# A change to a kernel

A Trainium2 kernel in raw Bass. Each change is traced through the code before it is run; then its result is given, and at the end why.

## The inputs

From the reference program:

~~~python
kernel_name = 'mk_seq_postln_d1_jaxref_r4_00c25b'
~~~

The reference program's inputs, by name, type and shape:

~~~text
L0_attn_hidden_states: float32 [8, 1024, 256]
L0_attn_Wq: float32 [256, 256]
L0_attn_bq: float32 [256]
L0_attn_Wk: float32 [256, 256]
L0_attn_bk: float32 [256]
L0_attn_Wv: float32 [256, 256]
L0_attn_bv: float32 [256]
L0_attn_Wo: float32 [256, 256]
L0_attn_bo: float32 [256]
L0_attn_gru_const: float32 [1, 16, 1, 1]
L0_attn_gru_W: float32 [8, 16]
L0_attn_gru_b: float32 [8]
L0_attn_rel_embed: float32 [80, 16]
L0_ffn_Wr: float32 [8, 256]
L0_ffn_W1: float32 [8, 256, 1024]
L0_ffn_b1: float32 [8, 1024]
L0_ffn_W2: float32 [8, 1024, 256]
L0_ffn_b2: float32 [8, 256]
L0_ffn_fw1: float32 [256, 1024]
L0_ffn_fb1: float32 [1024]
L0_ffn_fw2: float32 [1024, 256]
L0_ffn_fb2: float32 [256]
~~~

## The kernel

This version passes the check below. Parts that the changes do not touch are left out, as marked.

~~~python
import math
from contextlib import ExitStack
import numpy as np
import concourse.bass as bass
from concourse import mybir
P = 128
F32 = mybir.dt.float32
BF16 = mybir.dt.bfloat16
I32 = mybir.dt.int32
U32 = mybir.dt.uint32
ALU = mybir.AluOpType
ACT = mybir.ActivationFunctionType
AX = mybir.AxisListType
B, N, E = 8, 1024, 256
H, D = 16, 16
T = B * N
EC = E // P
HQ = 4
NI = N // P
NB, MAXD = 80, 200
NEG, POS = NB // 2 - 1, NB - 1
EPS = 1e-5
NE, TOPK, HID = 8, 2, 1024
CAP = max(int(1.25 * (T * TOPK / NE)), 4)
TT = T // P
RT = 256
SLOTS = NE * CAP
SPARE = SLOTS + T
ROWS = SPARE + RT
HC = HID // P
XW = E + 4
NETS = NE + 1
NTILE = (T * TOPK + NETS * (RT - 1)) // RT
FILL = 7
PIECES_Q = (0, 0, 1, 0, 2, 1)
PIECES_K = (0, 1, 0, 2, 0, 1)
def buckets(rel):
# ... lines 38 to 42 left out
    return (rel > 0) * nb + np.where(a < nb // 2, a, big)
REACH = int(max(r for r in range(N) if buckets(np.array(-r)) != NEG)) + 1
BAND = 2 * REACH + P - 2
LINE = BAND + P - 1
LO = REACH - 1
assert LO < 2 * P and BAND - LO < 3 * P
def shape_constants():
    v = (np.arange(LINE) - LO - (P - 1))[::-1]
    c = {"c_onehot": (np.arange(NB)[:, None] == buckets(v)[None, :]).astype(np.float32)}
    hd, hj = np.arange(P) // D, np.arange(P) // NI
    c["c_mask_hj"] = np.stack([(hd[:, None] + 8 * k == hj[None, :]) for k in range(EC)]).astype(np.float32)
    c["c_mask_h"] = np.stack([(hd[:, None] + 8 * k == np.arange(H)[None, :]) for k in range(EC)]).astype(np.float32)
    j, i = (np.arange(P) % NI)[:, None], np.arange(NI)[None, :]
    c["c_far"] = np.stack([j - i <= -2, j - i >= 2]).astype(np.float32)
    ind = np.zeros((32, N), np.float32)
# ... lines 58 to 63 stand in the diff
    c["c_token"] = (np.arange(TT)[None, :] * P + np.arange(P)[:, None]).astype(np.float32)
    c["c_tile"] = np.broadcast_to(np.arange(NTILE, dtype=np.float32), (P, NTILE))
    c["c_level"] = np.broadcast_to(np.arange(T // RT, dtype=np.float32) * RT, (P, T // RT))
    c["c_first"] = np.broadcast_to(np.arange(NETS, dtype=np.float32) * CAP, (P, NETS))
    c["c_step"] = np.broadcast_to(np.array([CAP] * NE + [T], np.float32), (P, NETS))
    fill = np.zeros((P, 2, XW), np.float32)
    fill[:, :, XW - 1] = T + np.arange(2)[None, :] * P + np.arange(P)[:, None]
    c["c_fill"] = fill.reshape(P, 2 * XW)
    c["c_before"] = (np.arange(P)[:, None] < np.arange(P)[None, :]).astype(np.float32)
    return c
def layer(nc, a, out):
    es = ExitStack()
    def dram(name, shape, dt):
        return nc.dram_tensor(name, shape, dt, kind="Internal").ap()
    line_d = dram("line_d", [H, LINE], F32)
    slab_d = dram("slab_d", [P, H, BAND], F32)
    q_d = dram("q_d", [3, B, E, N], BF16)
    k_d = dram("k_d", [3, B, E, N], BF16)
# ... lines 82 to 87 stand in the diff
    with es:
        def sem(name):
            return es.enter_context(nc.semaphore(name))
        def keep(name, shape, dt=F32):
            return es.enter_context(nc.sbuf_tensor(name, shape, dt))
        ident = keep("ident", [P, P])
# ... lines 94 to 100 stand in the diff
        merge(nc, a, ot_d, xg_d, acc_d, filled, ident, net_f, net_i, row_i)
        ffn(nc, a, xg_d, acc_d, ident, net_f, net_i, row_i)
        combine(nc, a, acc_d, out)
def project(nc, a, line_d, slab_d, fill, ident, q_d, k_d, far_d, v_d, gate_d):
    HT = N // 2
    NU = 4
    NS = NU + 1
    STORES = NS + 1
    with ExitStack() as es:
        def sb(name, shape, dt=F32):
            return es.enter_context(nc.sbuf_tensor(name, shape, dt))
        def sem(name):
            return es.enter_context(nc.semaphore(name))
# ... lines 114 to 116 left out
        falling = sb("falling", [P, H, BAND])
        slab = sb("slab", [P, H, BAND])
        ends = sb("ends", [P, 2, H])
        far_ends = sb("far_ends", [P, 2])
        far_mask = sb("far_mask", [P, 2, NI])
        far_t = sb("far_t", [P, NI])
        far_c = sb("far_c", [P, NI])
# ... lines 124 to 144 left out
        vt = sb("vt", [P, 2, 4, H, 2 * D])
# ... lines 146 to 149 left out
        pu = es.enter_context(nc.psum_tensor("pu", [P, 4, 512], F32))
        pv = es.enter_context(nc.psum_tensor("pv", [P, 2, 2, E], F32))
        pg = es.enter_context(nc.psum_tensor("pg", [P, 4, 2, H], F32))
# ... lines 153 to 174 left out
        def _(sp):
# ... lines 176 to 182 left out
            def store(b, s):
                t0 = s * HT
                sp.wait_ge(low_done, (2 * b + s + 1) * NS)
                for u in range(NU):
                    rows = slice((u % 2) * P, (u % 2 + 1) * P)
                    sp.dma_start((q_d, k_d)[u // 2][:, bass.ds(b, 1), rows, t0:t0 + HT].rearrange("s o p n -> p (s o) n"), parts[:, s, u]).then_inc(stored[s], 16)
                sp.dma_start(far_d[:, bass.ds(b, 1), :, t0:t0 + HT].rearrange("s o p n -> p (s o) n"), parts[:, s, NU]).then_inc(stored[s], 16)
                sp.wait_ge(v_read, (2 * b + s + 1) * 4)
                sp.dma_start(v_d[bass.ds(b * N + t0, HT), :].rearrange("(k p) n -> p k n", p=P),
                             vt[:, s].rearrange("p k h d -> p k (h d)")).then_inc(stored[s], 16)
                sp.wait_ge(slab_ready, 2 * (2 * b + s + 1))
                sp.dma_start(slab_d[:, bass.ds(2 * b + s, 1), :], slab[:, bass.ds(2 * b + s, 1), :]).then_inc(slab_stored, 16)
                if s == 1:
                    sp.wait_ge(gtok_done, 2 * b + 2)
                    sp.dma_start(gate_d[bass.ds(b, 1)].rearrange("o p n -> p (o n)"), gtok[:].rearrange("p a i h -> p (a i h)")).then_inc(g_stored, 16)
# ... lines 198 to 219 left out
        def _(pool):
# ... lines 221 to 228 left out
        def _(pe):
# ... lines 230 to 235 left out
            with pe.Fori(0, B) as b:
                for s in range(2):
                    h = 2 * b + s
                    pe.wait_ge(x_loaded[s], 16 * (b + 1))
                    for u in range(NU + 2):
# ... lines 241 to 247 left out
                        for c in range(EC):
                            mm = pe.matmul(pu[:, u % 4, :], w[:, c, :], xt[:, s, c, :], start=c == 0, stop=c == EC - 1)
                        mm.then_inc(unit_done, 1)
                    pe.wait_ge(v_read, 4 * h)
                    for t in range(4):
                        for c in range(EC):
                            mm = pe.matmul(pv[:, t // 2, t % 2, :], xt[:, s, c, t * P:(t + 1) * P], w_v[:, c, :], start=c == 0, stop=c == EC - 1)
# ... lines 255 to 257 left out
                    for t in range(4):
                        for c in range(EC):
                            mm = pe.matmul(pg[:, t].rearrange("p g h -> p (g h)"), xt[:, s, c, t * P:(t + 1) * P],
# ... lines 261 to 263 left out
        def _(act):
            act.wait_ge(loaded, 16 * len(weights))
            act.wait_ge(gates_set, 1)
            with act.Fori(0, B) as b:
                for s in range(2):
# ... lines 269 to 273 left out
                    for u in range(NU):
                        act.wait_ge(qk_full, h * NU + u + 1)
                        act.activation(parts[:, s, u, 0, :], full[:, u, :], ACT.Copy).then_inc(high_done, 1)
# ... lines 277 to 280 left out
                    for g in range(2):
                        act.wait_ge(unit_done, h * (NU + 2) + NU + g + 1)
                        act.activation(sig[:, g, :], pu[:, g, :], ACT.Sigmoid, bias=gate_bs[:, g:g + 1]).then_inc(sig_done, 1)
                    act.wait_ge(gl_done[s], b + 1)
                    act.wait_ge(g_step, 2 * h)
                    for g in range(2):
                        act.activation(gsig[:, g], pg[:, :, g, :], ACT.Sigmoid, bias=gate_bs[:, g:g + 1]).then_inc(gl_read, 1)
                    act.wait_ge(far_full, h + 1)
                    act.activation(parts[:, s, NU, 0, :], full[:, NU, :], ACT.Copy).then_inc(high_done, 1)
                    middle(NU)
        @block.vector
        def _(dve):
# ... lines 293 to 296 left out
            dve.tensor_reduce(wsum[:], gw[:], AX.X, ALU.add).then_inc(summed, 1)
# ... lines 298 to 302 left out
            dve.tensor_scalar(far_t[:], far_mask[:, 0, :], far_ends[:, 0:1], None, ALU.mult).then_inc(far_part, 1)
            dve.wait_ge(far_part, 1)
            dve.scalar_tensor_tensor(out=far_c[:], in0=far_mask[:, 1, :], scalar=far_ends[:, 1:2], in1=far_t[:],
                                     op0=ALU.mult, op1=ALU.add).then_inc(gates_set, 1)
# ... lines 307 to 309 left out
            for b in range(B):
                for s in range(2):
                    h = 2 * b + s
                    def rest_of(u):
                        dve.wait_ge(high_done, h * NS + u + 1)
                        dve.tensor_tensor(rest[:, u, :], full[:, u, :], parts[:, s, u, 0, :], ALU.subtract).then_inc(rest_done, 1)
                    dve.wait_ge(low_done, h * NS)
                    for u in range(NU):
                        dve.wait_ge(unit_done, h * (NU + 2) + u + 1)
                        scale = 1.0 / math.sqrt(D) if u < 2 else 1.0
                        dve.tensor_scalar(full[:, u, :], pu[:, u, :], b_qk[:, u // 2, u % 2:u % 2 + 1], scale, ALU.add, ALU.mult).then_inc(qk_full, 1)
                        if u > 0:
                            rest_of(u - 1)
                    rest_of(NU - 1)
                    dve.wait_ge(stored[s], 16 * STORES * b)
                    for t in range(4):
                        dve.wait_ge(v_done, 2 * h + t // 2 + 1)
                        dve.tensor_tensor(vt[:, s, t, :, 0:D], pv[:, t // 2, t % 2, :].rearrange("p (h d) -> p h d", d=D),
                                          b_v[:].rearrange("p (h d) -> p h d", d=D), ALU.add).then_inc(v_read, 1)
                    dve.wait_ge(sig_done, 2 * h + 2)
                    dve.tensor_scalar(gmix[:], sig[:, 1, :], gc_hj[:, 0:1], -1.0, ALU.mult, ALU.add).then_inc(mix_step, 1)
                    dve.wait_ge(mix_step, 2 * h + 1)
                    dve.tensor_tensor(gout[:], sig[:, 0, :], gmix[:], ALU.mult).then_inc(mix_step, 1)
                    dve.wait_ge(mix_step, 2 * h + 2)
                    for i in range(4):
                        ins = dve.tensor_scalar(full[:, NU, i * P:(i + 1) * P], gout[:, i * P:(i + 1) * P], 2.0,
                                                far_c[:, 4 * s + i:4 * s + i + 1], ALU.add, ALU.mult)
                    ins.then_inc(far_full, 1)
                    dve.wait_ge(gl_read, 2 * h + 2)
                    dve.tensor_tensor(gt1[:], gsig[:, 1], gc_h[:].rearrange("p (o h) -> p o h", o=1).to_broadcast([P, 4, H]), ALU.mult).then_inc(g_step, 1)
                    dve.wait_ge(g_step, 2 * h + 1)
                    dve.scalar_tensor_tensor(out=gt2[:], in0=gt1[:], scalar=-1.0, in1=gsig[:, 0], op0=ALU.add, op1=ALU.mult).then_inc(g_step, 1)
# ... lines 342 to 344 left out
                    for i in range(4):
                        ins = dve.tensor_scalar(gtok[:, :, 4 * s + i, :], gt2[:, i, :].rearrange("p (a h) -> p a h", h=4), 2.0, None, ALU.add)
                    ins.then_inc(gtok_done, 1)
                    rest_of(NU)
                    dve.wait_ge(slab_loaded, 16 * H)
                    dve.tensor_copy(slab[:, h, :], falling[:, h, ::-1]).then_inc(slab_turned, 1)
                    dve.wait_ge(slab_turned, h + 1)
                    for n, (lo, hi) in enumerate(((0, LO - P), (LO + 2 * P, BAND))):
# ... lines 353 to 613 stand in the diff
    TC, NB = 4, 3
    NCH = TT // TC
    PT = max(PARTS)
    ENDS = [sum(PARTS[:q + 1]) for q in range(len(PARTS))]
    TOP = [t + 7 for t in ENDS]
    SLOTS_N = TOP[-1] + NETS + 2
    LAST = len(PARTS) - 1
    with ExitStack() as es:
        def sb(name, shape, dt=F32):
            return es.enter_context(nc.sbuf_tensor("m_" + name, shape, dt))
        def sem(name):
            return es.enter_context(nc.semaphore("m_" + name))
        w_o = sb("w_o", [P, HQ, E])
        w_r = sb("w_r", [P, EC, NE])
        otl = sb("otl", [P, NB, HQ, TC * P])
        xr = sb("xr", [P, NB, TC, E])
        x1s = sb("x1s", [P, TT, XW])
# ... lines 631 to 637 left out
        lz, pr, oh1, oh2, tmp, taken, sel = (sb("r_" + n, [P, PT, NE]) for n in ("lz", "pr", "oh1", "oh2", "tmp", "taken", "sel"))
# ... lines 639 to 646 left out
        at = sb("at", [P, NETS])
# ... lines 648 to 650 left out
        level = sb("level", [P, T // RT])
        region = sb("region", [P, NETS])
        more = sb("more", [P, NETS, T // RT])
# ... lines 654 to 659 left out
        before = sb("before", [P, P])
        all1 = sb("all1", [P, P])
        slot_s = sb("slot_s", [P, TT, TOPK], U32)
        py = es.enter_context(nc.psum_tensor("m_py", [P, 3, 512], F32))
        px = es.enter_context(nc.psum_tensor("m_px", [P, 2, 512], F32))
        pl = es.enter_context(nc.psum_tensor("m_pl", [P, 2, 512], F32))
        pp = es.enter_context(nc.psum_tensor("m_pp", [P, 512], F32))
        loaded, w_zero = sem("loaded"), sem("w_zero")
        in_ready = [sem(f"in_ready{k}") for k in range(NB)]
# ... lines 669 to 671 left out
        step, shifted, exped, elig_done, counted, top_done, slots_done = (
            sem(n) for n in ("step", "shifted", "exped", "elig_done", "counted", "top_done", "slots_done"))
# ... lines 674 to 679 left out
        LOADS = len(consts) + 5
# ... lines 681 to 685 left out
        def _(sp):
# ... lines 687 to 704 left out
        def _(pool):
# ... lines 706 to 720 left out
        def _(pe):
# ... lines 722 to 726 left out
            def project_out(n):
# ... lines 728 to 732 left out
                for g in range(HQ):
                    mm = pe.matmul(py[:, n % 3, 0:E], otl[:, c % NB, g, t * P:(t + 1) * P], w_o[:, g, :], start=g == 0, stop=g == HQ - 1)
                mm.then_inc(y_done, 1)
            def turn(n):
                pe.wait_ge(x1_done, n + 1)
                if n >= 2:
                    pe.wait_ge(turned_out, n - 1)
                for k in range(EC):
                    mm = pe.transpose(px[:, n % 2, k * P:(k + 1) * P], x1s[:, n, k * P:(k + 1) * P], ident[:])
                mm.then_inc(turned, 1)
            def score(n):
# ... lines 744 to 747 left out
                for k in range(EC):
                    mm = pe.matmul(pl[:, q % 2, (n - begin(q)) * NE:(n - begin(q) + 1) * NE], x1t[:, n % 2, k * P:(k + 1) * P], w_r[:, k, :],
# ... lines 750 to 919 left out
def ffn(nc, a, xg_d, acc_d, ident, net_f, net_i, row_i):
    NROW = 4
    NX = 4
    KB = RT // P
    with ExitStack() as es:
        def sb(name, shape, dt=F32):
            return es.enter_context(nc.sbuf_tensor("f_" + name, shape, dt))
        def sem(name):
            return es.enter_context(nc.semaphore("f_" + name))
# ... lines 929 to 936 left out
        part = sb("part", [P, KB])
        wgt = sb("wgt", [P, NROW, KB])
        ids = sb("ids", [P, NROW, KB], U32)
        px = es.enter_context(nc.psum_tensor("f_px", [P, EC, 512], F32))
        ph = es.enter_context(nc.psum_tensor("f_ph", [P, 4, 512], F32))
        py = es.enter_context(nc.psum_tensor("f_py", [P, KB, 512], F32))
# ... lines 943 to 973 left out
            def turn(t):
                n = t % NX
                pe.wait_ge(x_in[n], (t // NX + 1) * 16)
                if t >= 1:
                    pe.wait_ge(out0, t)
                    pe.wait_ge(out1, t)
                for c in range(EC):
                    for k in range(KB):
                        mm = pe.transpose(px[:, c, k * P:(k + 1) * P], xin[:, n, k, c * P:(c + 1) * P], ident[:])
                mm.then_inc(turned, 1)
# ... lines 984 to 1089 left out
        def sb(name, shape, dt=F32):
            return es.enter_context(nc.sbuf_tensor("c_" + name, shape, dt))
        def sem(name):
            return es.enter_context(nc.semaphore("c_" + name))
        NBUF, G = 4, 4
        NG = TT // G
# ... lines 1096 to 1121 left out
            def store(g):
                act.wait_ge(res_done, (g + 1) * G)
                act.dma_start(rows(out, g), res[:, g % NBUF]).then_inc(stored[g % NBUF], 16)
# ... lines 1125 to 1193 left out
~~~

## The check

Each version is built for the chip and then run in the instruction-level simulator with its race detector on. The run must end, and the outputs must be finite and agree with the reference within bounds. A version can fail by a data race, a semaphore race, a deadlock, NaN or inf, wrong values, a read of memory that it has not written, or a refusal by the build. The simulator fills memory that was never written with NaN and refuses most reads of bytes that still belong to an earlier tile.

## Change 1, to the kernel above

~~~diff
--- before.py
+++ after.py
@@ -58,6 +58,7 @@
     for s in range(3):
         for b in range(NI):
             ind[8 * s + b, b * P:(b + 1) * P] = 1
+    ind[24:27] = 1
     c["c_ind"] = ind
     c["c_ident"] = np.eye(P, dtype=np.float32)
     c["c_order"] = np.broadcast_to(np.arange(NE, dtype=np.float32) - NE, (P, NE))
@@ -82,6 +83,8 @@
     far_d = dram("far_d", [3, B, P, N], BF16)
     v_d = dram("v_d", [T, 2 * E], F32)
     gate_d = dram("gate_d", [B, P, P], F32)
+    neg_d = dram("neg_d", [2, 3, 16, P], BF16)
+    rc_d = dram("rc_d", [2, 4, N // 2], F32)
     ot_d = dram("ot_d", [HQ, B, P, N], F32)
     xg_d = dram("xg_d", [ROWS, XW], F32)
     acc_d = dram("acc_d", [T + RT, E], F32)
@@ -94,7 +97,7 @@
         fill = keep("fill", [P, 2 * XW])
         filled = sem("filled")
         project(nc, a, line_d, slab_d, fill, ident, q_d, k_d, far_d, v_d, gate_d)
-        attend(nc, a, q_d, k_d, far_d, v_d, gate_d, slab_d, ot_d, ident, xg_d, acc_d, fill, filled)
+        attend(nc, a, q_d, k_d, far_d, v_d, gate_d, slab_d, neg_d, rc_d, ot_d, ident, xg_d, acc_d, fill, filled)
         net_f = keep("net_f", [P, NTILE])
         net_i = keep("net_i", [P, NTILE], I32)
         row_i = keep("row_i", [P, NTILE], I32)
@@ -353,261 +356,375 @@
                         dve.tensor_scalar(slab[:, h, lo:hi], slab[:, h, lo:hi], ends[:, n, h:h + 1], None, ALU.subtract).then_inc(slab_ready, 1)
 SIDE = (NI - 1) * P - LO
 WIDE = SIDE + N + LO
+NU = HQ * B
+NR = 16
+NH = 2 * NU
+NX = NH * NR
+NEAR_A = (((0, 1), (0, 1), (0, 1, 2), (1, 2, 3)), ((4, 5, 6), (4, 5, 6), (4, 5), (5, 6)))
+NEAR_B = (((2,), (2, 3), (3, 4), (5, 4)), ((2, 3), (7, 3), (6, 7), (7,)))
+NEAR_AV = (((1, 0, 4), (2, 0, 2), (2, 2, 2), (0, 0, 3), (3, 1, 3), (4, 2, 2), (5, 3, 1)),
+           ((6, 0, 4), (5, 0, 2), (5, 2, 2), (7, 1, 3), (4, 0, 3), (3, 0, 2), (2, 0, 1)))
+FAR = ((((6, 0, 4),), ((7, 0, 4),), ((5, 0, 3), (3, 0, 1)), ((4, 0, 2), (0, 3, 1))),
+       (((1, 0, 4),), ((0, 0, 4),), ((2, 1, 3), (4, 3, 1)), ((3, 2, 2), (7, 0, 1))))
+NF = 4 * len(FAR[0])
+FAR_AV = (((0, 6, 0, 2, 0), (0, 6, 2, 2, 2), (1, 7, 0, 2, 0), (1, 7, 2, 2, 2), (2, 5, 0, 3, 0), (2, 3, 0, 1, 3), (3, 4, 0, 2, 0), (3, 0, 3, 1, 2)),
+          ((0, 1, 0, 2, 0), (0, 1, 2, 2, 2), (1, 0, 0, 2, 0), (1, 0, 2, 2, 2), (2, 2, 1, 3, 0), (2, 4, 3, 1, 3), (3, 3, 2, 2, 0), (3, 7, 0, 1, 2)))
+NEAR_N = len(NEAR_AV[0])
+AV_N = NEAR_N + len(FAR_AV[0])
+FAR_AT, AV_AT, RAW_AT, INV_AT, END_AT = 6, 10, 25, 29, 35
+assert REACH <= 2 * P and NF == NR and AV_N < NR
 def window(i):
     return SIDE - (i * P - LO)
-def attend(nc, a, q_d, k_d, far_d, v_d, gate_d, slab_d, ot_d, ident, xg_d, acc_d, fill, filled):
-    R = NI * 4
-    STEPS = 4
-    BODIES = B // STEPS
+def place(s, j, c):
+    if s == 0:
+        return 4 * j + c if j < 4 else 14 + c if j == 4 else 3
+    return 4 * (j - 4) + c if j >= 4 else 16 + c if j == 3 else 3
+def attend(nc, a, q_d, k_d, far_d, v_d, gate_d, slab_d, neg_d, rc_d, ot_d, ident, xg_d, acc_d, fill, filled):
+    NG, NFB = 2, 3
     with ExitStack() as es:
         def sb(name, shape, dt=F32):
             return es.enter_context(nc.sbuf_tensor(name, shape, dt))
         def sem(name):
-            return es.enter_context(nc.semaphore(name))
+            return es.enter_context(nc.semaphore("a_" + name))
         qs = [sb(f"qs{k}", [P, 4, N], BF16) for k in range(2)]
         ks = [sb(f"ks{k}", [P, 4, N], BF16) for k in range(2)]
         vs = [sb(f"vs{k}", [P, NI, P]) for k in range(2)]
         gs = [sb(f"gs{k}", [P, NI, 4]) for k in range(2)]
         slab = sb("slab_a", [P, 4, BAND])
-        ind = sb("ind", [P, N])
-        gbias = [sb(f"gbias{k}", [P, WIDE]) for k in range(4)]
-        probs = sb("probs", [P, 2, N])
-        pts = sb("pts", [P, 2, 4, NI, P])
-        negm = sb("negm", [P, 4])
-        sums = sb("sums", [P, 2, 4])
-        rsum = sb("rsum", [P, 2, 4])
-        rs = sb("rs", [P, 2, 4, 32])
-        rsb = sb("rsb", [P, P])
-        ot = sb("ot", [P, 2, N])
+        gbias = [sb(f"gbias{k}", [P, WIDE]) for k in range(NG)]
+        tot = [sb(f"tot{k}", [P, N]) for k in range(2)]
+        probs = [sb(f"probs{k}", [P, 5 * P]) for k in range(2)]
+        near_t = [sb(f"near_t{k}", [P, 4, 18, P]) for k in range(2)]
+        far_t = [sb(f"far_t{k}", [P, 4, 512]) for k in range(NFB)]
+        negm = [sb(f"negm{k}", [P, NR]) for k in range(2)]
+        nfull = sb("nfull", [NR, P])
+        nrest = sb("nrest", [NR, P])
+        nparts = sb("nparts", [NR, 3, P], BF16)
+        raw = sb("raw", [P, 512])
+        sums = sb("sums", [P, NR])
+        rsum = sb("rsum", [P, NR])
+        rcb = sb("rcb", [P, 512])
+        ot = [sb(f"ot{k}", [P, 512]) for k in range(2)]
         sc = es.enter_context(nc.psum_tensor("sc", [P, 2, N], F32))
-        pt = es.enter_context(nc.psum_tensor("pt", [P, 3, 4, P], F32))
-        pop = es.enter_context(nc.psum_tensor("pop", [P, 2, 256], F32))
-        po, pr = pop[:, 0, 0:P], pop[:, 1, 0:P]
-        zeros_set, gbias_done, waited, pool_waited = (sem(x) for x in ("zeros_set", "gbias_done", "waited", "pool_waited"))
-        ind_in, consts_set = sem("ind_in"), sem("consts_set")
-        in_ready = [sem("in_ready0"), sem("in_ready1")]
+        pa = es.enter_context(nc.psum_tensor("pa", [P, 4, P], F32))
+        pb = es.enter_context(nc.psum_tensor("pb", [P, 4, P], F32))
+        fb = es.enter_context(nc.psum_tensor("fb", [P, 512], F32))
+        po = es.enter_context(nc.psum_tensor("po", [P, 512], F32))
+        ind_in, consts_set, zeros_set = sem("ind_in"), sem("consts_set"), sem("zeros_set")
+        qk_in = [sem("qk_in0"), sem("qk_in1")]
+        v_in = [sem("v_in0"), sem("v_in1")]
         slab_in = sem("slab_in")
-        scores_done, max_done, exp_done = (sem(x) for x in ("scores_done", "max_done", "exp_done"))
-        tr_done = sem("tr_done")
-        copied_a, copied_v = sem("copied_a"), sem("copied_v")
-        av_done, recip_done, rs_done, rcopied = (sem(x) for x in ("av_done", "recip_done", "rs_done", "rcopied"))
-        ot_done = [sem("ot_done0"), sem("ot_done1")]
+        gbias_done, scores_done, max_done, near_done = (sem(n) for n in ("gbias_done", "scores_done", "max_done", "near_done"))
+        turned_a, turned_b, copied_a, copied_b = (sem(n) for n in ("turned_a", "turned_b", "copied_a", "copied_b"))
+        neg_turned, neg_read, neg_step, neg_split, neg_out, neg_in = (sem(n) for n in ("neg_turned", "neg_read", "neg_step", "neg_split", "neg_out", "neg_in"))
+        far_done, far_exp, weighed, raw_done = (sem(n) for n in ("far_done", "far_exp", "weighed", "raw_done"))
+        sums_in, recip_done, rc_out, rcb_in, ot_done = (sem(n) for n in ("sums_in", "recip_done", "rc_out", "rcb_in", "ot_done"))
         ot_stored = [sem("ot_stored0"), sem("ot_stored1")]
-        LOADS = 17
         block = es.enter_context(nc.Block())
-        def by_scalar(r, half):
-            return half == 0 or r % 4 == 0
-        def halves(r, half):
-            n = [by_scalar(x // 2, x % 2) for x in range(2 * r + half + 1)]
-            return sum(n), len(n) - sum(n)
-        def bank(k, r, half):
-            return ((k * R + r) * 2 + half) % 3
-        per_body = SPARE // RT // (HQ * BODIES)
-        assert per_body % FILL == 0 and per_body * HQ * BODIES * RT == SPARE
-        SA, SV = halves(R - 1, 1)
-        rows = [(k, r) for k in range(STEPS) for r in range(R)]
-        def uses(body, k):
-            return body * (STEPS // 2) + k // 2
-        def blocks_before(m, k, i):
-            return m * NI + (i - 1 if i > 0 or k > 0 else 0)
+        QK = 16 * 16
+        assert SPARE // RT // FILL == 16
+        def where(x):
+            return x // 32, x // NR, x % NR
+        def due(x, at):
+            return x // NR - 1 - at // NR if x % NR == at % NR and 0 <= x // NR - 1 - at // NR < NH else None
+        def block_of(x):
+            return x // 4 % NI, x % 4
         @block.sync
         def _(sp):
-            sp.dma_start(ind[96:128, :], a["c_ind"]).then_inc(ind_in, 16)
+            def load_qk(u):
+                g, b, k = u // B, u % B, u % 2
+                if u >= 2:
+                    sp.wait_ge(scores_done, (u - 1) * 32)
+                    sp.wait_ge(gbias_done, (u - 1) * 32)
+                    sp.wait_ge(far_done, (u - 1) * 2 * NF)
+                for s in range(6):
+                    sp.dma_start(ks[k][D * s:D * s + D], k_d[PIECES_K[s], b, g * 64:(g + 1) * 64, :].rearrange("(h d) n -> d h n", d=D)).then_inc(qk_in[k], 16)
+                    sp.dma_start(qs[k][D * s:D * s + D], q_d[PIECES_Q[s], b, g * 64:(g + 1) * 64, :].rearrange("(h d) n -> d h n", d=D)).then_inc(qk_in[k], 16)
+                for s in range(3):
+                    sp.dma_start(qs[k][96 + 8 * s:104 + 8 * s], far_d[s, b, g * 32:(g + 1) * 32, :].rearrange("(h j) n -> j h n", j=NI)).then_inc(qk_in[k], 16)
+                sp.dma_start(gs[k][:].rearrange("p i h -> p (i h)"), gate_d[b, :, g * 32:(g + 1) * 32]).then_inc(qk_in[k], 16)
+            def load_v(u):
+                g, b, k = u // B, u % B, u % 2
+                if u >= 2:
+                    sp.wait_ge(weighed, (u - 1) * 2 * AV_N)
+                sp.dma_start(vs[k][:], v_d[b * N:(b + 1) * N, g * P:(g + 1) * P].rearrange("(j p) n -> p j n", p=P)).then_inc(v_in[k], 16)
+            def load_slab(g):
+                if g >= 1:
+                    sp.wait_ge(gbias_done, g * B * 32)
+                sp.dma_start(slab[:], slab_d[:, g * 4:(g + 1) * 4, :]).then_inc(slab_in, 16)
+            def place_neg(h):
+                k, s = h // 2 % 2, h % 2
+                sp.wait_ge(neg_split, h + 1)
+                sp.dma_start(neg_d[h % 2].rearrange("c r n -> r c n"), nparts[:]).then_inc(neg_out, 16)
+                sp.wait_ge(neg_out, (h + 1) * 16)
+                sp.dma_start(qs[k][120:123, :, s * 512:(s + 1) * 512], neg_d[h % 2].rearrange("c (h i) n -> c h (i n)", h=4)).then_inc(neg_in, 16)
+            def sums_out(h):
+                sp.wait_ge(raw_done, h + 1)
+                for hh in range(4):
+                    sp.dma_start(sums[32 * hh:32 * hh + 32, :], raw[32 * hh + D:32 * hh + D + 1, :].rearrange("p (q r) -> p q r", r=NR)).then_inc(sums_in, 16)
+            def recips_out(h):
+                sp.wait_ge(recip_done, h + 1)
+                sp.dma_start(rc_d[h % 2].rearrange("h (q r) -> (h q) r", r=NR), rsum[:]).then_inc(rc_out, 16)
+            def recips_in(h):
+                sp.wait_ge(rc_out, (h + 1) * 16)
+                if h >= 1:
+                    sp.wait_ge(ot_done, h)
+                for hh in range(4):
+                    sp.dma_start(rcb[32 * hh:32 * hh + 32, :], rc_d[h % 2, hh:hh + 1, :].to_broadcast([32, 512])).then_inc(rcb_in, 16)
+            def store(h):
+                g, b, s = h // 2 // B, h // 2 % B, h % 2
+                sp.wait_ge(ot_done, h + 1)
+                sp.dma_start(ot_d[g, b, :, s * 512:(s + 1) * 512], ot[h % 2][:]).then_inc(ot_stored[h % 2], 16)
+            sp.dma_start(tot[0][96:128, :], a["c_ind"]).then_inc(ind_in, 16)
+            load_slab(0)
+            sp.wait_ge(consts_set, 8)
+            load_qk(0)
+            load_qk(1)
+            load_v(0)
+            load_v(1)
             sp.dma_start(xg_d[SPARE:ROWS, :].rearrange("(p k) e -> p (k e)", k=2), fill[:]).then_inc(filled, 16)
             sp.dma_start(acc_d[T:T + RT, :].rearrange("(p k) e -> p k e", k=2),
                          fill[:].rearrange("p (k e) -> p k e", k=2)[:, :, 0:E]).then_inc(filled, 16)
-            sp.wait_ge(consts_set, 10)
-            with sp.Fori(0, HQ) as g:
-                with sp.Fori(0, BODIES) as bb:
-                    body = sp.snap(g * BODIES + bb)
-                    for k in range(STEPS):
-                        b = bb * STEPS + k
-                        kk = k % 2
-                        if k == 1:
-                            sp.wait_ge(gbias_done, body * (STEPS * R))
-                            sp.dma_start(slab[:], slab_d[:, bass.ds(g * 4, 4), :]).then_inc(slab_in, 16)
-                        sp.wait_ge(ot_done[kk], uses(body, k) * NI)
-                        for s in range(6):
-                            sp.dma_start(ks[kk][D * s:D * s + D], k_d[PIECES_K[s], bass.ds(b, 1), bass.ds(g * 64, 64), :].rearrange("o (h d) n -> d (o h) n", d=D)).then_inc(in_ready[kk], 16)
-                            sp.dma_start(qs[kk][D * s:D * s + D], q_d[PIECES_Q[s], bass.ds(b, 1), bass.ds(g * 64, 64), :].rearrange("o (h d) n -> d (o h) n", d=D)).then_inc(in_ready[kk], 16)
-                        for s in range(3):
-                            sp.dma_start(qs[kk][96 + 8 * s:104 + 8 * s], far_d[s, bass.ds(b, 1), bass.ds(g * 32, 32), :].rearrange("o (h j) n -> j (o h) n", j=NI)).then_inc(in_ready[kk], 16)
-                        sp.dma_start(vs[kk][:], v_d[bass.ds(b * N, N), bass.ds(g * P, P)].rearrange("(j p) n -> p j n", p=P)).then_inc(in_ready[kk], 16)
-                        sp.dma_start(gs[kk][:].rearrange("p i h -> p (i h)"), gate_d[bass.ds(b, 1), :, bass.ds(g * 32, 32)].rearrange("o p n -> p (o n)")).then_inc(in_ready[kk], 16)
-                    for c in range(per_body // FILL):
-                        row = body * (per_body * RT) + c * (FILL * RT)
-                        sp.dma_start(xg_d[bass.ds(row, FILL * RT), :].rearrange("(n p k) e -> p n (k e)", p=P, k=2),
-                                     fill[:].rearrange("p (o e) -> p o e", o=1).to_broadcast([P, FILL, 2 * XW])).then_inc(filled, 16)
+            for x in range(NX + NR + END_AT + 2):
+                u, h, r = where(x)
+                if due(x, 2) is not None:
+                    place_neg(due(x, 2))
+                if due(x, END_AT + 1) is not None:
+                    store(due(x, END_AT + 1))
+                if x % 32 == 22 and 2 <= u + 1 < NU:
+                    load_qk(u + 1)
+                if x % 32 == 26 and 2 <= u + 1 < NU:
+                    load_v(u + 1)
+                if x % (B * 32) == B * 32 - 2 and x // (B * 32) + 1 < HQ:
+                    load_slab(x // (B * 32) + 1)
+                if due(x, RAW_AT + 1) is not None:
+                    sums_out(due(x, RAW_AT + 1))
+                if due(x, INV_AT + 1) is not None:
+                    recips_out(due(x, INV_AT + 1))
+                if due(x, INV_AT + 3) is not None:
+                    recips_in(due(x, INV_AT + 3))
+                if x % 64 == 40 and x < NX:
+                    row = x // 64 * (FILL * RT)
+                    sp.dma_start(xg_d[row:row + FILL * RT, :].rearrange("(n p k) e -> p n (k e)", p=P, k=2),
+                                 fill[:].rearrange("p (o e) -> p o e", o=1).to_broadcast([P, FILL, 2 * XW])).then_inc(filled, 16)
+            for k in range(2):
+                sp.wait_ge(ot_stored[k], 16 * NH // 2)
         @block.gpsimd
         def _(pool):
             for t in gbias:
                 pool.memset(t[:], 0.0).then_inc(zeros_set, 1)
-            pool.wait_ge(zeros_set, 4)
-            with pool.Fori(0, HQ) as g:
-                with pool.Fori(0, BODIES) as bb:
-                    body = pool.snap(g * BODIES + bb)
-                    for k in range(STEPS):
-                        pool.wait_ge(in_ready[k % 2], (uses(body, k) + 1) * (16 * LOADS))
-                        if k == 0:
-                            pool.wait_ge(slab_in, (body + 1) * 16)
-                        for r in range(R):
-                            m = body * STEPS + k
-                            pool.wait_ge(max_done, m * R + (r - 3 if k > 0 or r > 3 else 0))
-                            pool.sem_inc(pool_waited, 1)
-                            pool.tensor_scalar(gbias[r % 4][:, SIDE:SIDE + BAND], slab[:, r % 4, :], gs[k % 2][:, r // 4, r % 4:r % 4 + 1], 1.0,
-                                               ALU.mult, ALU.mult).then_inc(gbias_done, 1)
+            pool.wait_ge(zeros_set, NG)
+            def gated(x):
+                u, h, r = where(x)
+                i, hh = block_of(x)
+                if x % 32 == 0:
+                    pool.wait_ge(qk_in[u % 2], (u // 2 + 1) * QK)
+                if x % (B * 32) == 0:
+                    pool.wait_ge(slab_in, (u // B + 1) * 16)
+                if x >= NG:
+                    pool.wait_ge(max_done, x - NG + 1)
+                pool.tensor_scalar(gbias[x % NG][:, SIDE:SIDE + BAND], slab[:, hh, :], gs[u % 2][:, i, hh:hh + 1], 1.0,
+                                   ALU.mult, ALU.mult).then_inc(gbias_done, 1)
+            def split_neg(h):
+                pool.wait_ge(neg_read, h + 1)
+                if h >= 1:
+                    pool.wait_ge(neg_out, h * 16)
+                pool.tensor_copy(nparts[:, 0, :], nfull[:]).then_inc(neg_step, 1)
+                pool.wait_ge(neg_step, 3 * h + 1)
+                pool.tensor_tensor(nrest[:], nfull[:], nparts[:, 0, :], ALU.subtract).then_inc(neg_step, 1)
+                pool.wait_ge(neg_step, 3 * h + 2)
+                pool.tensor_copy(nparts[:, 1, :], nrest[:]).then_inc(neg_step, 1)
+                pool.wait_ge(neg_step, 3 * h + 3)
+                pool.tensor_tensor(nparts[:, 2, :], nrest[:], nparts[:, 1, :], ALU.subtract).then_inc(neg_split, 1)
+            for x in range(NX + NR):
+                if x < NX:
+                    gated(x)
+                if x >= NR and x % NR == NG:
+                    split_neg(x // NR - 1)
         @block.tensor
         def _(pe):
-            pe.wait_ge(consts_set, 10)
-            with pe.Fori(0, HQ) as g:
-                with pe.Fori(0, BODIES) as bb:
-                    body = pe.snap(g * BODIES + bb)
-                    def scores(k, r):
-                        i, hh = r // 4, r % 4
-                        if r == 0:
-                            pe.wait_ge(in_ready[k % 2], (uses(body, k) + 1) * (16 * LOADS))
-                        for c in range(2):
-                            mm = pe.matmul(sc[:, r % 2, c * 512:(c + 1) * 512], qs[k % 2][:, hh, i * P:(i + 1) * P],
-                                           ks[k % 2][:, hh, c * 512:(c + 1) * 512], start=True, stop=True)
-                        mm.then_inc(scores_done, 1)
-                    def turn(k, r):
-                        m = body * STEPS + k
-                        for half in range(2):
-                            q = (k * R + r) * 2 + half - 3
-                            if q >= 0:
-                                k0, h0 = q // (2 * R), q % (2 * R)
-                                na, nv = halves(h0 // 2, h0 % 2)
-                                if by_scalar(h0 // 2, h0 % 2):
-                                    pe.wait_ge(copied_a, (body * STEPS + k0) * SA + na)
-                                else:
-                                    pe.wait_ge(copied_v, (body * STEPS + k0) * SV + nv)
-                            for j in range(4):
-                                jj = 4 * half + j
-                                mm = pe.transpose(pt[:, bank(k, r, half), j, :], probs[:, r % 2, jj * P:(jj + 1) * P], ident[:])
-                            mm.then_inc(tr_done, 1)
-                    def weigh(k, i, part):
-                        m = body * STEPS + k
-                        if part == 0:
-                            na, nv = halves(4 * i + 3, 1)
-                            pe.wait_ge(copied_a, m * SA + na)
-                            pe.wait_ge(copied_v, m * SV + nv)
-                            if i > 0:
-                                pe.wait_ge(ot_done[k % 2], uses(body, k) * NI + i)
-                            else:
-                                pe.wait_ge(ot_done[(k + 1) % 2], uses(body, k + 1) * NI)
-                        for j in range(3 * part, min(3 * part + 3, NI)):
-                            for hh in range(4):
-                                mm = pe.matmul(po[32 * hh:32 * hh + 32], vs[k % 2][:, j, 32 * hh:32 * hh + 32], pts[:, i % 2, hh, j, :],
-                                               start=j == 0, stop=j == NI - 1, skip_group_check=True)
-                        if part == 2:
-                            pe.wait_ge(rs_done, m * NI + i + 1)
-                            pe.transpose(pr, rs[:, i % 2, :, :].rearrange("p h o -> p (h o)"), ident[:]).then_inc(av_done, 1)
-                    scores(*rows[0])
-                    scores(*rows[1])
-                    for x in range(len(rows) + 4):
-                        if x < len(rows):
-                            pe.wait_ge(exp_done, (body * STEPS + rows[x][0]) * R + rows[x][1] + 1)
-                            if x + 2 < len(rows):
-                                scores(*rows[x + 2])
-                            turn(*rows[x])
-                        if x >= 4:
-                            k, r = rows[x - 4]
-                            if r % 4 < 3:
-                                weigh(k, r // 4, r % 4)
+            pe.wait_ge(consts_set, 8)
+            def scores(x):
+                u, h, r = where(x)
+                i, hh = block_of(x)
+                if x % 32 == 0:
+                    pe.wait_ge(qk_in[u % 2], (u // 2 + 1) * QK)
+                if x >= 2:
+                    pe.wait_ge(max_done, x - 1)
+                for c in range(2):
+                    mm = pe.matmul(sc[:, x % 2, c * 512:(c + 1) * 512], qs[u % 2][0:120, hh, i * P:(i + 1) * P],
+                                   ks[u % 2][0:120, hh, c * 512:(c + 1) * 512], start=True, stop=True)
+                mm.then_inc(scores_done, 1)
+            def turn(x):
+                u, h, r = where(x)
+                i, hh = block_of(x)
+                lo = max(i - 2, 0)
+                pe.wait_ge(near_done, x + 1)
+                if x >= 1:
+                    pe.wait_ge(copied_a, x)
+                for c, j in enumerate(NEAR_A[h % 2][i % 4]):
+                    mm = pe.transpose(pa[:, c, :], probs[x % 2][:, (j - lo) * P:(j - lo + 1) * P], ident[:])
+                mm.then_inc(turned_a, 1)
+                if x >= 1:
+                    pe.wait_ge(copied_b, x)
+                if r == 0 and h >= 1:
+                    pe.wait_ge(neg_read, h)
+                if r == NR - 1:
+                    turn_neg(h)
+                for c, j in enumerate(NEAR_B[h % 2][i % 4]):
+                    mm = pe.transpose(pb[:, c, :], probs[x % 2][:, (j - lo) * P:(j - lo + 1) * P], ident[:])
+                mm.then_inc(turned_b, 1)
+            def turn_neg(h):
+                pe.wait_ge(max_done, (h + 1) * NR)
+                pe.transpose(pb[0:NR, 2, :], negm[h % 2][:], ident[:]).then_inc(neg_turned, 1)
+            def far(h, t):
+                s, f, hh, k = h % 2, t // 4, t % 4, h // 2 % 2
+                if t == 0:
+                    pe.wait_ge(neg_in, (h + 1) * 16)
+                if h * NF + t >= 1:
+                    pe.wait_ge(far_exp, h * NF + t)
+                c = 0
+                for j, q, n in FAR[s][f]:
+                    i = 4 * s + q
+                    mm = pe.matmul(fb[:, c:c + n * P], ks[k][0:123, hh, j * P:(j + 1) * P], qs[k][0:123, hh, i * P:(i + n) * P],
+                                   start=True, stop=True)
+                    c += n * P
+                mm.then_inc(far_done, 1)
+            def weigh(h, m):
+                s, k = h % 2, h // 2 % 2
+                if m == 0:
+                    pe.wait_ge(copied_a, (h + 1) * NR)
+                    pe.wait_ge(copied_b, (h + 1) * NR)
+                    pe.wait_ge(v_in[k], (h // 4 + 1) * 16)
+                    if h >= 1:
+                        pe.wait_ge(raw_done, h)
+                if m < NEAR_N:
+                    j, q, n = NEAR_AV[s][m]
+                    c = place(s, j, q)
+                else:
+                    f, j, q, n, c = FAR_AV[s][m - NEAR_N]
+                    pe.wait_ge(far_exp, h * NF + 4 * f + 4)
+                for hh in range(4):
+                    if m < NEAR_N:
+                        of = near_t[h % 2][:, hh, c:c + n, :].rearrange("p c n -> p (c n)")
+                    else:
+                        of = far_t[(4 * h + f) % NFB][:, hh, c * P:(c + n) * P]
+                    mm = pe.matmul(po[32 * hh:32 * hh + 32, q * P:(q + n) * P], vs[k][:, j, 32 * hh:32 * hh + 32], of,
+                                   start=m == 0, stop=m == AV_N - 1, skip_group_check=True)
+                mm.then_inc(weighed, 1)
+            scores(0)
+            scores(1)
+            for x in range(NX + NR + AV_AT + NR):
+                if x + 2 < NX:
+                    scores(x + 2)
+                if 1 <= x <= NX:
+                    turn(x - 1)
+                h, m = (x - NR - AV_AT) // NR, (x - NR - AV_AT) % NR
+                if 0 <= h < NH and m < AV_N:
+                    weigh(h, m)
+                h, t = (x - NR - FAR_AT) // NR, (x - NR - FAR_AT) % NR
+                if 0 <= h < NH:
+                    far(h, t)
         @block.vector
         def _(dve):
-            for k in range(2):
-                dve.memset(qs[k][96:128], 0.0).then_inc(consts_set, 1)
             dve.wait_ge(ind_in, 16)
             for k in range(2):
                 for hh in range(4):
-                    dve.tensor_copy(ks[k][96:128, hh, :], ind[96:128, :]).then_inc(consts_set, 1)
-            with dve.Fori(0, HQ) as g:
-                with dve.Fori(0, BODIES) as bb:
-                    body = dve.snap(g * BODIES + bb)
-                    def bias_and_max(k, r):
-                        m = body * STEPS + k
-                        dve.wait_ge(gbias_done, m * R + r + 1)
-                        dve.wait_ge(scores_done, m * R + r + 1)
-                        dve.sem_inc(waited, 1)
-                        w = window(r // 4)
-                        dve.tensor_tensor_reduce(sc[:, r % 2, :], sc[:, r % 2, :], gbias[r % 4][:, w:w + N], -1.0, 3.0e38,
-                                                 ALU.add, ALU.min, negm[:, r % 4:r % 4 + 1]).then_inc(max_done, 1)
-                    def copy_out(k, r):
-                        m = body * STEPS + k
-                        i, hh = r // 4, r % 4
-                        if not by_scalar(r, 1):
-                            dve.wait_ge(tr_done, (m * R + r + 1) * 2)
-                            if hh == 1:
-                                dve.wait_ge(av_done, blocks_before(m, k, i))
-                            dve.tensor_copy(pts[:, i % 2, hh, 4:8, :], pt[:, bank(k, r, 1)]).then_inc(copied_v, 1)
-                    def reciprocals(k, i):
-                        m = body * STEPS + k
-                        dve.wait_ge(exp_done, m * R + 4 * i + 4)
-                        dve.reciprocal(rsum[:, i % 2, :], sums[:, i % 2, :]).then_inc(recip_done, 1)
-                        dve.wait_ge(recip_done, m * NI + i + 1)
-                        dve.wait_ge(av_done, blocks_before(m, k, i))
-                        dve.tensor_copy(rs[:, i % 2], rsum[:, i % 2, :].rearrange("p (h o) -> p h o", o=1).to_broadcast([P, 4, 32])).then_inc(rs_done, 1)
-                    def finish(k, i):
-                        m = body * STEPS + k
-                        if i == 0:
-                            dve.wait_ge(ot_stored[k % 2], uses(body, k) * 16)
-                        dve.wait_ge(rcopied, m * NI + i + 1)
-                        dve.wait_ge(av_done, m * NI + i + 1)
-                        dve.tensor_tensor(ot[:, k % 2, i * P:(i + 1) * P], po, rsb[:], ALU.mult).then_inc(ot_done[k % 2], 1)
-                    for x in range(len(rows) + 6):
-                        if x < len(rows):
-                            bias_and_max(*rows[x])
-                        if x >= 6 and rows[x - 6][1] % 4 == 3:
-                            finish(rows[x - 6][0], rows[x - 6][1] // 4)
-                        if 2 <= x <= len(rows) + 1:
-                            k, r = rows[x - 2]
-                            copy_out(k, r)
-                            if r % 4 == 3:
-                                reciprocals(k, r // 4)
+                    dve.tensor_copy(ks[k][96:128, hh, :], tot[0][96:128, :]).then_inc(consts_set, 1)
+            def bias_and_max(x):
+                u, h, r = where(x)
+                i, hh = block_of(x)
+                c = hh * 4 + i % 4
+                dve.wait_ge(gbias_done, x + 1)
+                dve.wait_ge(scores_done, x + 1)
+                if x == 0:
+                    dve.wait_ge(consts_set, 8)
+                if x >= 2:
+                    dve.wait_ge(near_done, x - 1)
+                if r == 0 and h >= 2:
+                    dve.wait_ge(neg_turned, h - 1)
+                w = window(i)
+                dve.tensor_tensor_reduce(tot[x % 2][:], sc[:, x % 2, :], gbias[x % NG][:, w:w + N], -1.0, 3.0e38,
+                                         ALU.add, ALU.min, negm[h % 2][:, c:c + 1]).then_inc(max_done, 1)
+            def copy_b(x):
+                u, h, r = where(x)
+                i, hh = block_of(x)
+                s, q = h % 2, i % 4
+                dve.wait_ge(turned_b, x + 1)
+                if r == 0 and h >= 2:
+                    dve.wait_ge(weighed, (h - 2) * AV_N + NEAR_N)
+                at = [place(s, j, q) for j in NEAR_B[s][q]]
+                step = at[1] - at[0] if len(at) > 1 else 1
+                dve.tensor_copy(near_t[h % 2][:, hh, at[0]:at[-1] + 1:step, :], pb[:, 0:len(at), :]).then_inc(copied_b, 1)
+            def read_neg(h):
+                dve.wait_ge(neg_turned, h + 1)
+                if h >= 1:
+                    dve.wait_ge(neg_split, h)
+                dve.tensor_copy(nfull[:], pb[0:NR, 2, :]).then_inc(neg_read, 1)
+            def invert(h):
+                dve.wait_ge(sums_in, (h + 1) * 64)
+                if h >= 1:
+                    dve.wait_ge(rc_out, h * 16)
+                dve.reciprocal(rsum[:], sums[:]).then_inc(recip_done, 1)
+            def finish(h):
+                dve.wait_ge(rcb_in, (h + 1) * 64)
+                if h >= 2:
+                    dve.wait_ge(ot_stored[h % 2], h // 2 * 16)
+                dve.tensor_tensor(ot[h % 2][:], raw[:], rcb[:], ALU.mult).then_inc(ot_done, 1)
+            for x in range(NX + NR + END_AT + 1):
+                if x < NX:
+                    bias_and_max(x)
+                if 2 <= x < NX + 2:
+                    copy_b(x - 2)
+                if due(x, 1) is not None:
+                    read_neg(due(x, 1))
+                if due(x, INV_AT) is not None:
+                    invert(due(x, INV_AT))
+                if due(x, END_AT) is not None:
+                    finish(due(x, END_AT))
         @block.scalar
         def _(act):
-            with act.Fori(0, HQ) as g:
-                with act.Fori(0, BODIES) as bb:
-                    body = act.snap(g * BODIES + bb)
-                    def exponential(k, r):
-                        m = body * STEPS + k
-                        i, hh = r // 4, r % 4
-                        act.wait_ge(max_done, m * R + r + 1)
-                        if k > 0 or r >= 2:
-                            act.wait_ge(tr_done, (m * R + r - 1) * 2)
-                        if hh == 0:
-                            act.wait_ge(rs_done, blocks_before(m, k, i))
-                        act.activation(probs[:, r % 2, :], sc[:, r % 2, :], ACT.Exp, bias=negm[:, r % 4:r % 4 + 1], scale=-1.0,
-                                       accum_out=sums[:, i % 2, hh:hh + 1]).then_inc(exp_done, 1)
-                    def copy_out(k, r):
-                        m = body * STEPS + k
-                        i, hh = r // 4, r % 4
-                        for half in range(2):
-                            if by_scalar(r, half):
-                                act.wait_ge(tr_done, (m * R + r) * 2 + half + 1)
-                                if hh == 0 and half == 0:
-                                    act.wait_ge(av_done, blocks_before(m, k, i))
-                                act.activation(pts[:, i % 2, hh, 4 * half:4 * half + 4, :], pt[:, bank(k, r, half)], ACT.Copy).then_inc(copied_a, 1)
-                    def copy_sums(k, i):
-                        m = body * STEPS + k
-                        act.wait_ge(av_done, m * NI + i + 1)
-                        act.activation(rsb[:], pr, ACT.Copy).then_inc(rcopied, 1)
-                    def store(k):
-                        act.wait_ge(ot_done[k % 2], (uses(body, k) + 1) * NI)
-                        act.dma_start(ot_d[bass.ds(g, 1), bass.ds(bb * STEPS + k, 1)].rearrange("o w p n -> p (o w n)"), ot[:, k % 2, :]).then_inc(ot_stored[k % 2], 16)
-                    for x in range(len(rows) + 5):
-                        if x > R and x % R == 10:
-                            store(x // R - 1)
-                        if x < len(rows):
-                            exponential(*rows[x])
-                        if x >= 5 and rows[x - 5][1] % 4 == 3:
-                            copy_sums(rows[x - 5][0], rows[x - 5][1] // 4)
-                        if 1 <= x <= len(rows):
-                            copy_out(*rows[x - 1])
-                    store(STEPS - 1)
-            for k in range(2):
-                act.wait_ge(ot_stored[k], 16 * HQ * B // 2)
+            def exp_near(x):
+                u, h, r = where(x)
+                i, hh = block_of(x)
+                c = hh * 4 + i % 4
+                lo, hi = max(i - 2, 0) * P, (min(i + 2, NI - 1) + 1) * P
+                act.wait_ge(max_done, x + 1)
+                if x >= 2:
+                    act.wait_ge(turned_b, x - 1)
+                act.activation(probs[x % 2][:, 0:hi - lo], tot[x % 2][:, lo:hi], ACT.Exp, bias=negm[h % 2][:, c:c + 1], scale=-1.0).then_inc(near_done, 1)
+            def exp_far(h, t):
+                s, f, hh = h % 2, t // 4, t % 4
+                g = 4 * h + f - NFB
+                w = sum(n for _, _, n in FAR[s][f]) * P
+                if hh == 0 and g >= 0:
+                    act.wait_ge(weighed, g // 4 * AV_N + NEAR_N + 2 * (g % 4 + 1))
+                act.wait_ge(far_done, h * NF + t + 1)
+                act.activation(far_t[(4 * h + f) % NFB][:, hh, 0:w], fb[:, 0:w], ACT.Exp).then_inc(far_exp, 1)
+            def copy_a(x):
+                u, h, r = where(x)
+                i, hh = block_of(x)
+                s, q = h % 2, i % 4
+                act.wait_ge(turned_a, x + 1)
+                if r == 0 and h >= 2:
+                    act.wait_ge(weighed, (h - 2) * AV_N + NEAR_N)
+                c, n = place(s, NEAR_A[s][q][0], q), len(NEAR_A[s][q])
+                act.activation(near_t[h % 2][:, hh, c:c + 4 * n - 3:4, :], pa[:, 0:n, :], ACT.Copy).then_inc(copied_a, 1)
+            def copy_raw(h):
+                act.wait_ge(weighed, (h + 1) * AV_N)
+                if h >= 1:
+                    act.wait_ge(ot_done, h)
+                act.activation(raw[:], po[:], ACT.Copy).then_inc(raw_done, 1)
+            for x in range(NX + NR + RAW_AT + 1):
+                if x < NX:
+                    exp_near(x)
+                h, t = (x - 1 - NR - FAR_AT) // NR, (x - 1 - NR - FAR_AT) % NR
+                if 0 <= h < NH:
+                    exp_far(h, t)
+                if due(x, RAW_AT) is not None:
+                    copy_raw(due(x, RAW_AT))
+                if 1 <= x <= NX:
+                    copy_a(x - 1)
 PARTS = (20, 18, 15, 11)
 assert sum(PARTS) == TT and TT % 4 == 0
 def merge(nc, a, ot_d, xg_d, acc_d, filled, ident, net_f, net_i, row_i):
~~~

### Trace

1. Hunks in order.
- `ind[24:27] = 1`: rows 24 to 26 of `c_ind`, which land on partitions 120 to 122 of `ks`.
- New DRAM `neg_d [2,3,16,128]` bf16 and `rc_d [2,4,512]`; the call to `attend` passes both.
- New index tables and `place`; NU = 32, NH = 64, NX = 1024, NF = 16, AV_N = 15.
- `attend` is rewritten as unrolled loops: SBUF `tot, probs, near_t, far_t, negm, nfull, nrest, nparts, raw, sums, rsum, rcb, ot`; PSUM `sc, pa, pb, fb, po`; new semaphores; the memset of `qs[k][96:128]` is removed.

2. Space and constants. PSUM: `sc` 4 banks plus four of 2 KiB, 8 banks. SBUF in bytes per partition: qs and ks 32768, vs 8192, near_t 73728, far_t 24576, tot 8192, probs 5120, raw, rcb and ot 8192, gbias 2 × 1920 × 4 = 15360 (WIDE = 896 + 1024). The slab has BAND < 640, so under 10240. With the small tiles the total is about 190 KB, below 208 KiB. `load_qk` issues 12 + 3 + 1 = 16 DMAs, equal to QK = 256. The fills at x % 64 == 40 number 16, and 16 × 7 × 256 = 28672 = SPARE (8 × 2560 + 8192).

3. Removed memset: is an unwritten row of `qs` read? `scores` reads rows 0:120, written by `load_qk` (0 to 95, 96 to 119). `far` reads 0:123; rows 120:123 of half s come from `place_neg(h)`. FAR[0] covers query blocks 0 to 3 and FAR[1] blocks 4 to 7, and `far` waits `neg_in >= (h+1)*16` at t = 0. Every read row has a writer.

4. `near_t` slots, s = 0. q = 0: A writes 0, 4; B writes 8. q = 1: A 1, 5; B 9, 13. q = 2: A 2, 6, 10; B 14, 16. q = 3: A 7, 11, 15; B 3, 17. NEAR_AV reads 4–7, 8–9, 10–11, 0–2, 13–15, 16–17, 3: all written. For s = 1 the writes are 0, 4, 8 / 16 / 1, 5, 9 / 13, 17 / 2, 6 / 10, 14 / 7, 11 / 15, but q = 0 has B = (2, 3), giving slots 3 and 16. The reads are 8–11, 4–5, 6–7, 13–15, 0–2, 16–17, 3: all written. In `po`, m = 0 has (q, n) = (0, 4), so `start` covers the whole bank in each quadrant.

5. Bank `pb` has two readers on DVE. `turn_neg(h)` writes `pb[0:16, 2, :]` after `copied_b >= x`. `copy_b(16h+15)` and `read_neg(h)` both sit at DVE x = 16h+17 (due(17, 1) = 0). The next PE write, `turn(16h+16)`, waits `copied_b >= 16h+16` and `neg_read >= h+1`. The opposite case: of PE's signals `read_neg` waits only `neg_turned`, while the B transposes of the same turn follow in that bank. `copy_b` precedes it on DVE and waits `turned_b >= 16h+16`, which covers them.

6. Deadlock around `place_neg(0)`. SP x = 18 waits `neg_split >= 1`. Pool runs `gated(18)`, then `split_neg(0)`, at x = 18; `gated(18)` needs `max_done >= 17`, from DVE x = 16. `split_neg` needs `neg_read >= 1` from DVE x = 17, which needs `turn(15)` at PE x = 16. That in turn needs `near_done >= 16` and `max_done >= 16`, both earlier. No cycle.

7. Deadlock at the load of u + 1 = 2. SP x = 54 waits `scores_done >= 32`, `gbias_done >= 32`, `far_done >= 32`. far(1, 15) is at PE x = 16 + 6 + 16 + 15 = 53, before `scores(64)` at PE x = 62 needs the load. `load_v(2)` at x = 58 waits `weighed >= 30`; weigh(1, 14) is at PE x = 56. `load_slab(1)` at SP x = 254 waits `gbias_done >= 256`; `gated(255)` needs `max_done >= 254`, reached from PE x = 251. PE's needs from SP up to there (`place_neg(14)` at x = 242, `load_qk(8)` at 246) come earlier in SP order. The chain holds.

8. Tail of half h: `copy_raw` at x = 16h+41, `sums_out` +42, `invert` +45, `recips_out` +46, `recips_in` +48, `finish` +51, `store` +52. `copy_raw(1)` at 57 waits `ot_done >= 1` from DVE 51. Does that cover the `sums_out(0)` DMA reading `raw`? `finish(0)` follows `rcb_in`, `rc_out`, `recip_done`, `sums_in >= 64`: covered transitively. `sums_out(1)` rewrites `sums` after SP waited `recip_done >= 1`. `rc_d[0]` is rewritten at h = 2 after SP waited `ot_done >= 1` in `store(0)`. `recips_in(1)` waits `ot_done >= 1` before writing `rcb`. For h = 63 the last indices are 1049 to 1060, inside ranges of 1066 (ACT), 1076 (DVE) and 1077 (SP).

9. `neg_d[h % 2]` reuse. `place_neg(2)` at SP x = 50 overwrites what `place_neg(0)` read, and SP never waits on `neg_in`. It waits `neg_split >= 3`, which follows `neg_read >= 3`, `neg_turned >= 3` at PE x = 48, and PE passed `neg_in >= 16` at x = 22. The same chain puts `far(0, 15)` (PE x = 37) behind it. For `neg_in` itself: the increment to 32 is issued at SP x = 34 behind `neg_turned >= 2` at PE x = 32, after PE's wait at x = 22. One DMA is in flight at a time.

10. `far_t` ring. Buffer (4h+f) % 3 reuses that of g = 4h+f−3. `exp_far` waits `weighed >= g//4*15 + 7 + 2(g%4+1)`; FAR_AV has two entries per f, so the count matches. exp_far(0, 12) at ACT x = 35 needs 9, weigh(0, 8) at PE x = 34, which needs `far_exp >= 4` from ACT x = 26. weigh(0, 13) at PE 39 needs `far_exp >= 16` from ACT 38, fed by far(0, 15) at PE 37. exp_far(1, 0) at ACT 39 needs 11, from PE 36. All point backwards.

11. `negm[h % 2]` reuse: DVE x = 32 overwrites column 0 after `neg_turned >= 1` and `near_done >= 31`. `tot[0]` first waits `consts_set >= 8`. `probs` reuse waits `turned_b >= x-1`, and matmuls complete in program order, so the A transposes are covered. `gbias` reuse waits `max_done >= x-1`.

12. Values. `negm` is min(−(s+bias)) = −max over the full row. Near: exp(−tot + negm), with `tot` holding the scaled sum as `sc` did. Far: kᵀq includes the far rows and the three `neg` pieces against ones, so it gives exp(s − max). Row r = hh×4 + i%4 matches `"c (h i) n -> c h (i n)"`. For i = 0, near covers 0, 1, 2 and far 6, 7, 5, 3, 4; for i = 3, near 1 to 5 and far 6, 7, 0. Blocks at distance ≥ 3 have |rel| ≥ 257, outside the band.

13. Sums and operands. `sums_out` takes row 32hh + 16 of `raw`, which is the softmax sum only if `vt[..., D]` holds ones; the lines that fill it are left out. The same DMA rearranges one partition of 512 into [1, 32, 16] against a [32, 16] destination, with later dims staying within the partition. The Trainium skill does not say how unequal dim-0 sizes pair. Pool's split touches SBUF only, on 16 partitions, with a wait between each step.

14. Weighing. No wait traced leaves a cycle, race or unwritten read. The open points rest on unseen lines or builder behaviour: the ones column of `vt` and the shape of the `sums_out` DMA. The riskiest new access is the shared bank `pb`, closed by `pe.wait_ge(neg_read, h)` and `dve.wait_ge(turned_b, x + 1)`. The version is expected to pass.

Verdict before the run: it passes the check (chance of passing: 57 in 100).

### Result

The version passed the check. It also gave the right result on a Trainium2 chip.

## Why change 1 passed

A near version failed with a data race:

~~~text
PsumBankConflict: PSUM bank conflict (core 0): PE WRITE(pb) and the earlier DVE READ(pb) both use PSUM bank 5, partitions 0-31, and nothing orders them: the earlier instruction is DVE instruction #519 and engine PE is only synchronized with DVE instructions through #518.
Prior Instruction I-24037 : DVE TensorCopy wait:S[a_neg_turned]>=1 out=[dt.float32@nfull_set:[[128, 16], [1, 128]]] in=[dt.float32@pb_set+256:[[512, 16], [1, 128]]]  update:S[a_neg_read]++1
[cut]
~~~

From that version to this one:

~~~diff
--- before.py
+++ after.py
@@ -568,5 +568,5 @@
                 if x >= 1:
                     pe.wait_ge(copied_b, x)
-                if r == 1 and h >= 1:
+                if r == 0 and h >= 1:
                     pe.wait_ge(neg_read, h)
                 if r == NR - 1:
~~~

The tightest place is PSUM tensor `pb`, which holds both the B transposes and the transposed `negm` in `pb[0:NR, 2, :]`. On DVE, `copy_b(16h+15)` and then `read_neg(h)` are issued at x = 16h+17. The next PE write into `pb` is the B transposes of `turn(16h+16)`, where r == 0. `pe.wait_ge(copied_b, x)` covers only `copy_b`; the later `read_neg` is covered by `if r == 0 and h >= 1: pe.wait_ge(neg_read, h)`.

The near version waited at `r == 1`, one turn late. Its message names the reader: I-24037, `pb_set+256` read into `nfull_set`, incrementing `a_neg_read`. It is DVE #519, while PE was synchronized only through #518, the instruction just before it, which in DVE's order is `copy_b(15)`. The PE write is a B transpose of `turn(16)`, the first going into `pb[:, 0, :]`, since from `scores(20)` on PE waits for `max_done >= 19`, which follows `read_neg(0)`: other columns, same bank 5, partitions 0-31.

The rule is stated by the Trainium skill page "PSUM — Partial Sum Buffer": two engines must be kept apart per bank and 32-partition quadrant, even on disjoint columns, since a collision raises an error and readers can get wrong data. The message agrees with it. The near version on a chip: not run.

The trace in hindsight. Step 5 decided it: it placed `copy_b` and `read_neg` at DVE x = 16h+17 and named the `neg_read` wait in `turn(16h+16)`, the line the near version moved. Step 4's first list for s = 1 gave "0, 4, 8 / 16" for q = 0; B = (2, 3) writes slots 3 and 16, as that step corrected itself. Step 7 counted `load_qk(8)` among PE's needs up to x = 251, but PE first needs it in `scores(256)` at x = 254; the conclusion stands. Step 13 rested on left-out lines for the ones in `vt` and left open how the `sums_out` DMA pairs [1, 32, 16] with [32, 16]; the correct result in the simulator and on the chip settles both. Step 2's slab size rested on the bound for BAND, since `buckets` is left out.

To carry over. When a change parks a second result in spare columns of a PSUM bank already in use, list every reader of that bank in each engine's order and check that the next TensorE write waits on the last of them, at the right loop trip.
